# Audio encoder layer with token convolution, attention and expert routing

A Trainium2 kernel in raw Bass, and a series of changes to it. Each change is traced through the code, then its result is given.

The kernel first builds token rows by matmul over eight PSUM banks, then runs software-pipelined bodies from -2 to `B`, each of 96 steps, so that different stages of neighbouring sequences overlap. In a body the PE writes attention scores to `st_bank` (banks 0 to 2) and a second product to `mx_bank` (banks 3 to 5). ScalarE takes `Exp` of the scores into `probs`, and VectorE reduces the second product to row maxima. Side tasks listed in `FILLS` go through `misc` (bank 7) in the middle bodies and through several banks in the first and last. After the bodies, `run_slots` drives the engines over slots of routed rows in a ring of six, and counting semaphores such as `s_mx`, `s_red`, `s_free` and `s_in` hold all cross-engine order.

## The inputs

The reference program's inputs, by name, type and shape:

~~~text
x: float32 [16, 750, 23]
L0_tok_W: float32 [128, 115]
L0_tok_b: float32 [128]
L0_tok_gamma: float32 [128]
L0_tok_beta: float32 [128]
L0_attn_Wq: float32 [128, 128]
L0_attn_bq: float32 [128]
L0_attn_Wk: float32 [128, 128]
L0_attn_bk: float32 [128]
L0_attn_Wv: float32 [128, 128]
L0_attn_bv: float32 [128]
L0_attn_Wo: float32 [128, 128]
L0_attn_bo: float32 [128]
L0_ffn_Wr: float32 [128, 8]
L0_ffn_br: float32 [8]
L0_ffn_W1: float32 [8, 128, 512]
L0_ffn_b1: float32 [8, 512]
L0_ffn_W2: float32 [8, 512, 128]
L0_ffn_b2: float32 [8, 128]
~~~

## The kernel

This version passes the check below. Parts that the changes do not touch are left out, as marked.

~~~python
import concourse.bass as bass
from concourse import mybir
from contextlib import ExitStack
def audio_tower(
    nc: bass.Bass,
    x_t: bass.AP,
    tok_w: bass.AP,
    tok_b: bass.AP,
    gamma: bass.AP,
    beta: bass.AP,
    wq: bass.AP,
    bq: bass.AP,
    wk: bass.AP,
    bk: bass.AP,
    wv: bass.AP,
    bv: bass.AP,
    wo: bass.AP,
    bo: bass.AP,
    wr: bass.AP,
    br: bass.AP,
    w1: bass.AP,
    b1: bass.AP,
# ... lines 23 to 25 left out
):
# ... lines 27 to 29 left out
    ALU = mybir.AluOpType
    ACT = mybir.ActivationFunctionType
    AX = mybir.AxisListType
    FEAT, B, T = x_t.shape
    TAPS, D = tok_w.shape
    CONTEXT = TAPS // FEAT
    L = T - CONTEXT + 1
    HALF = L // 2
    H = 8
    DH = D // H
    NT = -(-L // D)
    LP = NT * D
    LAST = L - (NT - 1) * D
    GH = 4
    QUAD = 32
    E, _, HID = w1.shape
    JH = HID // D
    EPS = 1e-5
    SCALE = DH ** -0.5
    NTOK = B * L
    CAP = (-(-NTOK // D) + 1) * D
    DEAD = E * CAP
    SLOTS = (NTOK + E * (D - 1)) // D + 1
    ROUND = 6
    assert SLOTS <= 128
    FAR = 1 << 20
    ROW = 2 * D + 4
    ID, GATE = 2 * D, 2 * D + 1
    Q_PARTS = (0, 0, 1, 1, 0, 2)
    K_PARTS = (0, 1, 0, 1, 2, 0)
    KR = len(Q_PARTS) * DH
    KM = KR + 2
    STEPS = H * 2 * NT
    PASS = NT * GH
    GROUPS = STEPS // GH
    LEAD = 60
    PARTS = 1
    WEIGH_AT = (7, 11, 15, 19, 23, 27)
    OUT_AT = 4
    LN1_AT = (19, 21, 24, 25, 26, 28)
    LN2_AT = (40, 43, 45, 46, 48, 49)
    GATE_AT, H_AT = 73, (19, 26)
    T_AT, INV_AT, MULT_AT, BACK_AT, REST_AT = (55, 59, 6, 8), (66, 9), (85, 11), (12, 16), (24, 38)
    ROUTE_AT = (56, 57, 58, 60, 61, 63)
    RANK_AT = (78, 81, 82, 87, 89)
    LOAD1_AT = (26, 29, 32, 35, 38, 40, 46, 48, 50, 52, 54, 56)
    LOAD0_AT = (92, 94, 97, 99, 102, 104, 107, 109, 111, 114, 116, 118)
    SCATTER_AT = (0, 3, 6, 9, 12, 15)
    N_ST, N_MX, N_P = 3, 3, 3
    WIDE = 16
    CHUNKS = ((0, 1), (1, 3), (3, 6), (6, 9), (9, 12), (12, B))
    SPAN = B * T - (CONTEXT - 1)
    q_dram = nc.dram_tensor("q_parts_dram", (D, 3, L), bf16).ap()
    k_dram = nc.dram_tensor("k_parts_dram", (D, 3, L), bf16).ap()
    rows_dram = nc.dram_tensor("routed_rows_dram", (DEAD + D, ROW), fp32).ap()
    out_rows = out.rearrange("b t d -> (b t) d")
    ctx = ExitStack()
    with ctx:
        def sb(name, shape, dt=fp32):
            return ctx.enter_context(nc.sbuf_tensor(name, shape, dt))
        def sem(name):
            return ctx.enter_context(nc.semaphore(name))
        seq = sb("seq", [128, B * LP])
        RING, QW = N_P * GH * HALF, H * LP // 2
# ... lines 94 to 104 left out
        q_rest, k_rest = sb("q_rest", [128, L]), sb("k_rest", [128, L])
        q_part, k_part = sb("q_part", [128, 3, L], bf16), sb("k_part", [128, 3, L], bf16)
        h_t = sb("h_t", [128, LP])
        h_cur = sb("h_cur", [128, NT, D])
        xn_t = sb("xn_t", [128, LP])
        o_un = sb("o_un", [128, 2, LP])
        wo_t, bv_all, bo_t = (o_un[:, 0, D * n:D * (n + 1)] for n in range(3))
        merged_t = sb("merged_t", [128, LP])
        rows = sb("rows", [128, NT, ROW])
        half_max = sb("half_max", [128, STEPS])
        neg_max = sb("neg_max", [128, STEPS // 2])
        max_parts = sb("max_parts", [128, 2, NT, 2, GH], bf16)
        max_rows = [sb(f"max_rows{g}", [2 * GH, L], bf16) for g in range(2)]
        stats = sb("stats", [128, NT, 6])
        mv = sb("mv", [128, NT, 2])
        var_eps = sb("var_eps", [128, NT])
        m_diff, m_both, m_ss, m_half, m_mean, m_var = (sb(f"m_{n}", [128, NT]) for n in ("diff", "both", "ss", "half", "mean", "var"))
        n_diff, n_both, n_ss, n_half, n_mean, n_var = (sb(f"n_{n}", [128, NT]) for n in ("diff", "both", "ss", "half", "mean", "var"))
        rstd = sb("rstd", [128, NT])
# ... lines 124 to 169 left out
        W_ALL = B1 + JH
        w_sb = seq[:, 0:E * W_ALL].rearrange("p (e n) -> p e n", e=E)
        W_LAST = -(-E * W_ALL // LP)
        pad_row = sb("pad_row", [128, ROW])
        pad_i = sb("pad_i", [1, E], i32)
        region = sb("region", [128, E])
        lane = sb("lane", [128, 1])
        tiles_i = sb("tiles_i", [128, E], i32)
        count, tiles_f, tiles, cum, skip_e, zero_e, beyond, beyond_w = (sb(n, [128, E]) for n in (
            "count", "tiles_f", "tiles", "cum", "skip_e", "zero_e", "beyond", "beyond_w"))
        slot_e, slot_r, slot_r0 = sb("slot_e", [128, 1]), sb("slot_r", [128, 1]), sb("slot_r0", [128, 1])
        slot_e_i, slot_r_i = sb("slot_e_i", [1, 128], i32), sb("slot_r_i", [1, 128], i32)
        def of_ring(first, n):
            return p_ring[:, first:first + n]
        slot_rows = [of_ring(ROW * n, ROW) for n in range(ROUND)]
        slot_y = [of_ring(ROUND * ROW + D * n, D) for n in range(ROUND)]
        slot_xt = [of_ring(ROUND * (ROW + D) + D * n, D) for n in range(2)]
        slot_ht = [of_ring(ROUND * (ROW + D) + 2 * D + HID * n, HID) for n in range(2)]
        slot_w = [seq[:, W_ALL * n:W_ALL * (n + 1)] for n in (E, E + 1)] + [values[1][:, :, :, :].rearrange("p t h c -> p (t h c)")[:, 0:W_ALL]]
        slot_id = sb("slot_id", [128, ROUND], i32)
        N_W = len(slot_w)
        FRONT_BANKS, TAIL_BANKS = (0, 1, 2, 3, 4, 5, 6, 7), (7, 0, 1, 2, 3, 4, 5)
        psum = ctx.enter_context(nc.psum_tensor("psum", [128, 8, 512], fp32))
        st_bank = [psum[:, n, :] for n in range(N_ST)]
        mx_bank = [psum[:, N_ST + n, :] for n in range(N_MX)]
        o_bank = psum[:, 6, :]
        misc = psum[:, 7, :]
        misc_b = misc.bitcast(bf16)
        s_tokw = sem("s_tokw")
        s_tokb = sem("s_tokb")
        s_const = sem("s_const")
        s_w = sem("s_w")
        s_frames = [sem(f"s_frames{n}") for n in range(len(CHUNKS))]
        s_rest = [sem(f"s_rest{n}") for n in range(len(CHUNKS))]
        s_tok = sem("s_tok")
        s_tok_y = sem("s_tok_y")
        s_tok_st = sem("s_tok_st")
        s_bn_pow = sem("s_bn_pow")
# ... lines 208 to 228 left out
        s_mrow = sem("s_mrow")
        s_turn = sem("s_turn")
        s_rt = sem("s_rt")
        s_gate = sem("s_gate")
        s_gated = sem("s_gated")
        s_ids = sem("s_ids")
        s_rk = sem("s_rk")
        s_scat = sem("s_scat")
        s_tab = sem("s_tab")
        s_tab_t = sem("s_tab_t")
        s_pad = sem("s_pad")
        s_in = [sem(f"s_in{n}") for n in range(ROUND)]
        s_out = [sem(f"s_out{n}") for n in range(ROUND)]
        s_fx = sem("s_fx")
        s_fxt = sem("s_fxt")
        s_f1 = sem("s_f1")
        s_fr = sem("s_fr")
        s_fw = sem("s_fw")
        s_f2 = sem("s_f2")
# ... lines 248 to 255 left out
        FIRST_LOOP = 1
        FILLS = (("HTOK", 0, 9), ("HTOK", 1, 13), ("PROJ", 0, 17), ("PROJ", 1, 27), ("MAX1", 0, 41), ("XNT", 0, 46),
                 ("XNT", 1, 49), ("Q", 0, 53), ("Q", 1, 57), ("K", 0, 61), ("K", 1, 65), ("V", 0, 73),
                 ("RANK", 0, 77), ("V", 1, 85), ("MAX0", 0, 88))
        EMPTY_AT = {("HTOK", 0): 9, ("HTOK", 1): 14, ("MAX1", 0): 42, ("XNT", 0): 46, ("XNT", 1): 50,
                    ("Q", 0): (53, 54), ("Q", 1): (57, 58), ("K", 0): (61, 62), ("K", 1): (66, 70),
                    ("V", 0): 73, ("V", 1): 86, ("MAX0", 0): 88}
        STAGE = {"V": 2, "MAX1": 0, "HTOK": 2, "XNT": 2, "PROJ": -1, "Q": 2, "MAX0": 1, "K": 2, "RANK": -1}
        def live(i, ahead):
            return not isinstance(i, int) or 0 <= i + ahead < B
        def fills_before(i):
            def count(n):
                return sum(0 <= n + STAGE[name] < B for name, *_ in FILLS)
            if isinstance(i, int):
                return sum(count(n) for n in range(-2, i))
            return (i - FIRST_LOOP) * len(FILLS) + sum(count(n) for n in range(-2, FIRST_LOOP))
        def fill(i, task, part):
            k = 0
            for name, p, _ in FILLS:
                if (name, p) == (task, part):
                    return fills_before(i) + (k + 1)
                k += live(i, STAGE[name])
        def bank(i, task, part):
            n = fill(i, task, part) - fills_before(i) - 1
            if is_body(i, FIRST_BODY):
                return psum[:, n % len(FRONT_BANKS), :]
            if is_body(i, LAST_BODY):
                return psum[:, TAIL_BANKS[n % len(TAIL_BANKS)], :]
            return misc
        def bank_free(engine, i, task, part):
            ahead = {FIRST_BODY: len(FRONT_BANKS), LAST_BODY: len(TAIL_BANKS)}.get(i, 1)
            wait(engine, s_free, max(fill(i, task, part) - ahead, fills_before(i)))
        def in_turn(engine, i, task, part):
            if is_body(i, FIRST_BODY) or is_body(i, LAST_BODY):
                wait(engine, s_free, fill(i, task, part) - 1)
        def scores(i, s):
            return i * STEPS + (s + 1)
        def maximum_of(i, s):
            return (i, s + LEAD) if s + LEAD < STEPS else (i + 1, s + LEAD - STEPS)
        def run_bodies(engine, body):
            for i in range(-2, FIRST_LOOP):
                body(i, i % 2)
            for i in range(FIRST_LOOP, B + 1):
                body(i, i % 2)
        def run_slots(engine, ahead, turn):
            for s in range(ROUND):
                turn(s, s, 0)
            rounds = (SLOTS - ahead) // ROUND
            with engine.Fori(1, rounds) as v:
                for u in range(ROUND):
                    turn(v * ROUND + u, u, v)
            for s in range(rounds * ROUND, SLOTS):
                turn(s, s % ROUND, s // ROUND)
        ROUTES, RANKS, MERGED = 6, 4, 4
        TABLES = 11
        TURNS = 10
        def ln_done(b):
            return 3 + (b - 1) if b > 0 else 0
        def ln_p_done(b):
            return 3 + (b - 1) * (MERGED + 3) if b > 0 else 0
        def ln2_p_done(r):
            return r * (MERGED + 4)
        def later(s, n, r, k):
            return s + k, (n + k) % ROUND, r + (n + k) // ROUND
        FIRST_BODY, LAST_BODY = -2, B
        def is_body(i, number):
            return isinstance(i, int) and i == number
        def norm_rows(ops, dst, src, mean_var, r_root, counter):
            for t in range(NT):
                last = ops.tensor_scalar(dst(t), src(t), mean_var[:, t, 0:1], r_root[:, t:t + 1],
                                         ALU.subtract, ALU.mult)
            last.then_inc(counter, 1)
        def split(engine, ops, counts, i, name):
            full, rest, part, k = {"Q": (q_full, q_rest, q_part, 0), "K": (k_full, k_rest, k_part, 3)}[name]
            done = (i + 2) * 6 + k
            engine.wait_ge(s_free, fill(i, name, 1))
            ops.tensor_tensor(rest[:, :], full[:, :], part[:, 0, :], ALU.subtract).then_inc(s_split, 1)
            wait_apart(engine, s_split, done + 1, counts)
            ops.tensor_scalar(part[:, 1, :], rest[:, :], 1.0, None, ALU.mult).then_inc(s_split, 1)
            engine.wait_ge(s_split, done + 2)
            ops.tensor_tensor(part[:, 2, :], rest[:, :], part[:, 1, :], ALU.subtract).then_inc(s_split, 1)
        def pad_regions(engine, experts):
            engine.wait_ge(s_tab, 1)
            for e in experts:
                first = engine.value_load(pad_i[0:1, e:e + 1], min_val=0, max_val=DEAD - D)
                engine.dma_start(rows_dram[bass.ds(first, D), :], pad_row[:, :]).then_inc(s_pad, 16)
        def wait(engine, semaphore, value):
            if not isinstance(value, int) or value > 0:
                engine.wait_ge(semaphore, value)
        def wait_apart(engine, semaphore, value, counts):
            engine.wait_ge(semaphore, value)
            engine.sem_inc(counts, 1)
        def kn(kt):
            return LAST if kt == NT - 1 else D
        def step_of(s):
            p, kt, j = s // PASS, s % PASS // GH, s % GH
            return p // 2, p % 2, kt, GH * (p // 2) + j, j
        def load_patches(engine, c, low, high):
            t0, t1 = CHUNKS[c][0] * T, min(CHUNKS[c][1] * T, SPAN)
            taps = bass.AP(x_t.tensor, x_t.offset + low * B * T + t0, [[B * T, high - low], [1, CONTEXT], [1, t1 - t0]])
            engine.dma_start(patches[CONTEXT * low:CONTEXT * high, t0:t1], taps)\
                  .then_inc((s_frames if low == 0 else s_rest)[c], 16)
        def load_tok_w(engine, low, high):
            engine.dma_start(tok_w_sb[CONTEXT * low:CONTEXT * high, :],
                             tok_w.rearrange("(k f) d -> f k d", f=FEAT)[low:high, :, :]).then_inc(s_tokw, 16)
# ... lines 361 to 397 left out
            def store_k(i, part):
                if part == 0:
                    sp.wait_ge(s_free, fill(i, "K", 1))
                else:
                    sp.wait_ge(s_split, (i + 2) * 6 + part + 4)
                sp.dma_start(k_dram[:, part, :], k_part[:, part, :]).then_inc(s_k_w[part], 16)
# ... lines 404 to 413 left out
            def body(i, par):
                if live(i, 1):
                    wait(sp, s_st, i * STEPS if live(i, -1) else 0)
                    load_parts(1 - par, 1, "Q", (0, 1, 2), i, iter(LOAD1_AT))
                if live(i, 0):
                    sp.wait_ge(s_free, fill(i, "MAX1", 0))
                    for n in range(2):
                        sp.dma_start(q_rows[par][KR + n:KR + n + 1, GH:H, 0:L],
                                     max_rows[1][GH * n:GH * (n + 1), :]).then_inc(s_mrow, 16)
                if live(i, 1):
                    load_parts(1 - par, 1, "K", (0, 1, 2), i, iter(LOAD1_AT[6:]))
                if isinstance(i, int) and i == W_LAST + 2:
                    sp.wait_ge(s_ln2, W_LAST + 1)
                    sp.dma_start(w_sb[:, :, W1:W1 + HID], w1.rearrange("e p n -> p e n")).then_inc(s_w, 16)
                    for e in range(E):
                        sp.dma_start(w_sb[:, e, W2:W2 + HID].rearrange("p (j n) -> p j n", j=JH),
                                     w2[e].rearrange("(j p) n -> p j n", p=128)).then_inc(s_w, 16)
                    sp.dma_start(w_sb[:, :, B2:B2 + D], b2.partition_broadcast(128)).then_inc(s_w, 16)
                    sp.dma_start(w_sb[:, :, B1:B1 + JH], b1).then_inc(s_w, 16)
                if live(i, 2):
                    wait(sp, s_ld[1], (i + 2) * 192)
                    store_q(i, range(3 if is_body(i, FIRST_BODY) else 1))
                    store_k(i, 0)
                if live(i, 1):
                    sp.wait_ge(s_free, fill(i, "MAX0", 0))
                    for n in range(2):
                        sp.dma_start(q_rows[1 - par][KR + n:KR + n + 1, 0:GH, 0:L],
                                     max_rows[0][GH * n:GH * (n + 1), :]).then_inc(s_mrow, 16)
                if live(i, 2):
                    if not is_body(i, FIRST_BODY):
                        store_q(i, (1, 2))
                        store_k(i, 1)
                        store_k(i, 2)
                    if live(i, 0):
                        sp.wait_ge(s_st, scores(i, STEPS // 2 - 1))
                    load_first_heads(i, par)
# ... lines 450 to 454 left out
            def load_slot(s, n, r):
                if not isinstance(r, int) or r > 0:
                    sp.wait_ge(s_fy, s - (ROUND - 1))
                first = sp.value_load(slot_r_i[0:1, bass.ds(s, 1)], min_val=0, max_val=DEAD)
                sp.dma_start(slot_rows[n][:, :], rows_dram[bass.ds(first, D), :]).then_inc(s_in[n], 16)
# ... lines 460 to 593 left out
        def _(act):
# ... lines 595 to 597 left out
            for n in range(2 * B):
                b, half = n // 2, n % 2
                act.wait_ge(s_tok, n + 1)
                nc.scalar.activation(seq[:, b * LP + half * HALF:b * LP + (half + 1) * HALF],
                                     psum[:, n % 8, 0:HALF], ACT.Relu, bias=tok_b_sb[:, 0:1]).then_inc(s_tok_y, 1)
            act.wait_ge(s_tok_st, 2 * B + 5)
            act.wait_ge(s_vec_c, 1)
            def normed(b, k):
                last = nc.scalar.activation(h_t[:, HALF * k:HALF * (k + 1)], seq[:, bass.ds(b * LP + HALF * k, HALF)],
                                            ACT.Identity, bias=bn_shift[:, 0:1], scale=bn_scale[:, 0:1])
                if k == 1:
                    last.then_inc(s_ht, 1)
            normed(0, 0)
            normed(0, 1)
            def copy_out(i, name, part, dst):
                act.wait_ge(s_misc, fill(i, name, part))
                in_turn(act, i, name, part)
                if name == "HTOK":
                    nc.scalar.copy(h_wr[:, (i + 2) % 4, 3 * part:3 * (part + 1), :].rearrange("p t e -> p (t e)"),
                                   bank(i, name, part)[:, 3 * D:3 * D + 3 * E])
                nc.scalar.copy(dst, bank(i, name, part)[:, 0:3 * D]).then_inc(s_free, 1)
            def max_out(i, b, g, name):
                act.wait_ge(s_misc, fill(i, name, 0))
                wait(act, s_mrow, (b - 1) * 64 + 32 * (g + 1) if not isinstance(b, int) or b > 0 else 0)
                nc.scalar.copy(max_rows[g][:, :], misc_b[0:2 * GH, 0:L]).then_inc(s_free, 1)
            def q_or_k(i, name, half, k):
                full, part, bias, scale = {"Q": (q_full, q_part, bq4, SCALE), "K": (k_full, k_part, bk_sb, 1.0)}[name]
                dst = (full[:, :] if k == 0 else part[:, 0, :])[:, HALF * half:HALF * (half + 1)]
                if k == 0:
                    act.wait_ge(s_misc, fill(i, name, half))
                    in_turn(act, i, name, half)
                    if name == "Q":
                        wait(act, s_q_w, (i + 2) * 48)
                    else:
                        for n in range(3):
                            wait(act, s_k_w[n], (i + 2) * 16)
                last = nc.scalar.activation(dst, bank(i, name, half)[:, 0:HALF], ACT.Identity, bias=bias[:, 0:1], scale=scale)
                if k == 1:
                    last.then_inc(s_free, 1)
            def values_out(i, k):
                act.wait_ge(s_misc, fill(i, "V", k))
                in_turn(act, i, "V", k)
                nc.scalar.copy(values[(i + 2) % 3][:, 3 * k:3 * (k + 1), :, 0:DH],
                               bank(i, "V", k)[:, 0:3 * D].rearrange("p (t h d) -> p t h d", t=3, h=H)).then_inc(s_free, 1)
            def constants():
                act.wait_ge(s_cp, 2)
                nc.scalar.copy(wo_t, st_bank[0][:, 0:D]).then_inc(s_ca, 1)
                act.wait_ge(s_cp, 3)
                nc.scalar.copy(wo_wr[:, D:D + E], st_bank[2][:, 0:E])
                nc.scalar.copy(bo_t, mx_bank[0][:, 0:D]).then_inc(s_ca, 1)
            def body(i, par):
                if is_body(i, FIRST_BODY + 1):
                    constants()
                for s in range(STEPS):
                    if live(i, 0):
                        g, qh, kt, h, j = step_of(s)
                        G = s // GH
                        if j == 0:
                            wait(act, s_pv, i * GROUPS + (G - N_P + 1))
                        act.wait_ge(s_st, scores(i, s))
                        nc.scalar.activation(probs[0:kn(kt), G % N_P, j, :], st_bank[s % N_ST][0:kn(kt), 0:HALF],
                                             ACT.Exp).then_inc(s_exp, 1)
                    if s % PASS == OUT_AT:
                        b, p = (i, s // PASS - 1) if s >= PASS else (i - 1, 3)
                        if live(i, 0 if s >= PASS else -1):
                            act.wait_ge(s_pv, b * GROUPS + NT * (p + 1))
                            if p % 2 == 0:
                                wait(act, s_turn, (b - 1) * TURNS + 2 * p + 2 if b > 0 else 0)
                            nc.scalar.copy(o_un[:, p // 2, p % 2 * HALF:(p % 2 + 1) * HALF], o_bank[:, 0:HALF])\
                              .then_inc(s_o, 1)
                    if s == EMPTY_AT["MAX1", 0] and live(i, 0):
                        max_out(i, i, 1, "MAX1")
                    for part in range(2):
                        if s == EMPTY_AT["HTOK", part] and live(i, 2):
                            wait(act, s_ln_p, ln_p_done(i + 2))
                            copy_out(i, "HTOK", part, h_cur[:, 3 * part:3 * (part + 1), :].rearrange("p t d -> p (t d)"))
                        if s == EMPTY_AT["XNT", part] and live(i, 2):
                            copy_out(i, "XNT", part, xn_t[:, 3 * D * part:3 * D * (part + 1)])
                        for name in ("Q", "K"):
                            for k in range(2):
                                if s == EMPTY_AT[name, part][k] and live(i, 2):
                                    q_or_k(i, name, part, k)
                        if s == EMPTY_AT["V", part] and live(i, 2):
                            values_out(i, part)
                    if s == EMPTY_AT["MAX0", 0] and live(i, 1):
                        max_out(i, i + 1, 0, "MAX0")
                    if s == GATE_AT and live(i, -1):
                        act.wait_ge(s_gated, 3 * (i - 1) + 1)
                        nc.scalar.activation(g_exp[:, :], g_diff[:, :], ACT.Exp).then_inc(s_gate, 1)
                    if s in H_AT and live(i, 3):
                        normed(i + 3, H_AT.index(s))
# ... lines 689 to 700 left out
            def xt_evac(s, n):
                act.wait_ge(s_fx, s + 1)
                if not isinstance(s, int) or s >= 2:
                    act.wait_ge(s_f1, s - 1)
                nc.scalar.copy(slot_xt[n % 2][:, :], psum[:, n % 2, 0:D]).then_inc(s_fxt, 1)
            def act_turn(s, n, r):
                if not isinstance(s, int) or s + 1 < SLOTS:
                    xt_evac(s + 1, n + 1)
                relu(s, n)
# ... lines 710 to 712 left out
        def _(dve):
# ... lines 714 to 727 left out
            for n in range(2 * B):
                dve.wait_ge(s_tok_y, n + 1)
                b, half = n // 2, n % 2
                nc.vector.bn_stats(bn_stats[:, n, :],
                                   seq[:, b * LP + half * HALF:b * LP + (half + 1) * HALF]).then_inc(s_tok_st, 1)
            dve.wait_ge(s_tok_st, 2 * B)
            nc.vector.bn_aggr(bn_mv[:, :], bn_stats[:, :, :]).then_inc(s_tok_st, 1)
            dve.wait_ge(s_tok_st, 2 * B + 1)
            nc.vector.tensor_scalar(bn_var[:, :], bn_mv[:, 1:2], EPS, None, ALU.add).then_inc(s_tok_st, 1)
            dve.wait_ge(s_const, 16 * 18)
            nc.vector.tensor_scalar(bq4[:, :], bq_sb[:, :], SCALE, None, ALU.mult).then_inc(s_vec_c, 1)
            dve.wait_ge(s_tok, 2 * B)
            for n in range(2):
                nc.vector.memset(q_rows[n][0:KR, :, L:LP], 0.0)
            dve.wait_ge(s_cp, 1)
            nc.vector.tensor_tensor(wr_c[:, :], wr_sb[:, :], psum[:, 0, 0:E], ALU.subtract).then_inc(s_cw, 1)
            nc.vector.tensor_copy(bv_all, bv_sb[:, 0:1].to_broadcast([128, D])).then_inc(s_cw, 1)
            dve.wait_ge(s_bn_pow, 1)
# ... lines 746 to 751 left out
            def layer_stats(k, tiles_of, st, counter):
                op = nc.vector.bn_stats(st[:, k, :], tiles_of[:, k, 0:D])
                if k == NT - 1:
                    op.then_inc(counter, 1)
            def layer_moments(st, mean_var, out_var, counter, done):
                wait_apart(dve, counter, done + 1, s_apart_v)
                for t in range(NT):
                    last = nc.vector.bn_aggr(mean_var[:, t, :], st[:, t, :])
                last.then_inc(counter, 1)
                dve.wait_ge(counter, done + 2)
                nc.vector.tensor_scalar(out_var[:, :], mean_var[:, :, 1], EPS, None, ALU.add).then_inc(counter, 1)
            def maxima(b, g, n):
                k = 3 * g
                full = neg_max[:, 24 * g:24 * (g + 1)].rearrange("p (h t) -> p t h", h=GH)
                if n == 0:
                    dve.wait_ge(s_red, b * STEPS + STEPS // 2 * (g + 1))
                    nc.vector.tensor_reduce(neg_max[:, 24 * g:24 * (g + 1)],
                                            half_max[:, 48 * g:48 * (g + 1)].rearrange("p (n a) -> p n a", a=2),
                                            AX.X, ALU.max, negate=True).then_inc(s_max, 1)
                elif n == 1:
                    dve.wait_ge(s_max, b * 6 + (k + 1))
                    nc.vector.tensor_copy(max_parts[:, g, :, 0, :], full).then_inc(s_max, 1)
                else:
                    dve.wait_ge(s_max, b * 6 + (k + 2))
                    nc.vector.tensor_tensor(max_parts[:, g, :, 1, :], full, max_parts[:, g, :, 0, :], ALU.subtract)\
                      .then_inc(s_max, 1)
            def turn(r, g, k):
                first = LP // 2 * k
                dve.wait_ge(s_o, r * 4 + 2 * (g + 1))
                nc.vector.transpose(by_tok[:, g, first:first + LP // 2], o_un[:, g, first:first + LP // 2])\
                  .then_inc(s_turn, 1)
            def inverse(r, g):
                dve.wait_ge(s_turn, r * TURNS + 4 * g + 2)
                nc.vector.reciprocal(r_den[:, g, :], by_tok[:, g, :].rearrange("p (n c) -> p n c", c=QUAD)[:, :, DH])\
                  .then_inc(s_turn, 1)
# ... lines 787 to 792 left out
            def turn_back(r, k):
                dve.wait_ge(s_turn, r * TURNS + 8)
                first = LP // 2 * k
                nc.vector.transpose(merged_t[:, first:first + LP // 2], merged[:, first:first + LP // 2]).then_inc(s_turn, 1)
            def constants():
                dve.wait_ge(s_cp, 2)
                nc.vector.tensor_tensor(bo_all[:, :], bo_bc[:, :], st_bank[1][:, 0:D], ALU.add).then_inc(s_cv, 1)
                dve.wait_ge(s_cp, 4)
                nc.vector.tensor_copy(row_c[:, :], mx_bank[1][:, 0:E]).then_inc(s_cv, 1)
            def residual(i, r, k):
                dve.wait_ge(s_misc, fill(i, "PROJ", k))
                in_turn(dve, i, "PROJ", k)
                if k == 0:
                    dve.wait_ge(s_ln_p, ln_p_done(r + 1))
                    wait(dve, s_scat, r * (NT * 16))
                both = bank(i, "PROJ", k)[:, 0:3 * (D + E)].rearrange("p (t d) -> p t d", t=3)
                nc.vector.tensor_tensor(raw[:, 3 * k:3 * (k + 1), :], both[:, :, D:D + E],
                                        h_wr[:, r % 4, 3 * k:3 * (k + 1), :], ALU.add)
                nc.vector.tensor_tensor(
                    rows[:, 3 * k:3 * (k + 1), 0:D], both[:, :, 0:D],
                    seq[:, bass.ds(r * LP + 3 * D * k, 3 * D)].rearrange("p (t d) -> p t d", t=3), ALU.add)\
                    .then_inc(s_free, 1)
            def per(a):
                return a[:, :].unsqueeze(2).to_broadcast([128, NT, E])
            def router(i, r, k):
                if k == 1:
                    dve.wait_ge(s_ln2_p, ln2_p_done(r) + (MERGED + 3 if r < B - 1 else 3))
                    nc.vector.reduce_max(top[:, :], logits[:, :, :], AX.X).then_inc(s_rt, 1)
                elif k == 2:
                    dve.wait_ge(s_rt, r * ROUTES + 1)
# ... lines 823 to 828 left out
                elif k == 4:
                    dve.wait_ge(s_rt, r * ROUTES + 3)
                    nc.vector.reduce_max(best[:, :], scored2[:, :, :], AX.X).then_inc(s_rt, 1)
                elif k == 5:
                    dve.wait_ge(s_rt, r * ROUTES + 4)
# ... lines 834 to 839 left out
            def ranks(i, r, k):
# ... lines 841 to 847 left out
                elif k == 1:
                    dve.wait_ge(s_rk, r * RANKS + 1)
                    nc.vector.tensor_tensor(next_row[:, :], bank(i, "RANK", 0)[:, NT * E:(NT + 1) * E], next_row[:, :],
                                            ALU.add)\
                      .then_inc(s_free, 1)
                elif k == 2:
                    nc.vector.tensor_tensor(place1[:, :, :], place[:, :, :], onehot[:, 0:NT, :], ALU.mult)\
                      .then_inc(s_rk, 1)
                elif k == 3:
                    dve.wait_ge(s_rk, r * RANKS + 2)
                    nc.vector.reduce_sum(pos[:, :], place1[:, :, :], AX.X).then_inc(s_rk, 1)
                else:
                    dve.wait_ge(s_rk, r * RANKS + 3)
                    nc.vector.tensor_tensor(pos_i[:, :], pos[:, :], far[:, :], ALU.add).then_inc(s_rk, 1)
            def body(i, par):
                if is_body(i, FIRST_BODY + 1):
                    constants()
                for s in range(STEPS):
                    b, m = maximum_of(i, s)
                    if 0 <= b < B:
                        dve.wait_ge(s_mx, b * STEPS + (m + 1))
                        nc.vector.tensor_reduce(half_max[:, m:m + 1], mx_bank[m % N_MX][:, 0:HALF], AX.X, ALU.max)\
                          .then_inc(s_red, 1)
                    for g, at in ((1, STEPS - 1 - LEAD), (0, STEPS + STEPS // 2 - 1 - LEAD)):
                        if at <= s < at + 3 and live(i, 1 - g):
                            maxima(i + 1 - g, g, s - at)
                    for g, ahead in ((0, 0), (1, -1)):
                        if live(i, ahead):
                            if s in T_AT[2 * g:2 * g + 2]:
                                turn(i + ahead, g, T_AT.index(s) % 2)
                            if s == INV_AT[g]:
                                inverse(i + ahead, g)
                            if s == MULT_AT[g]:
                                normalise(i + ahead, g)
                    if s in BACK_AT and live(i, -1):
                        turn_back(i - 1, BACK_AT.index(s))
                    if s in LN1_AT and live(i, 2):
                        if s == LN1_AT[0]:
                            dve.wait_ge(s_free, fill(i, "HTOK", 1))
                            wait(dve, s_ln_p, ln_p_done(i + 2))
                        layer_stats(LN1_AT.index(s), h_cur, stats, s_ln)
                        if s == LN1_AT[-1] and is_body(i, FIRST_BODY):
                            layer_moments(stats, mv, var_eps, s_ln, 0)
                    if s == 33 and is_body(i, FIRST_BODY):
                        dve.wait_ge(s_ln_p, 1)
                        norm_rows(nc.vector, lambda t: xn[:, t, :], lambda t: h_cur[:, t, :], mv, rstd, s_ln_p)
                    if s in REST_AT and live(i, -1):
                        residual(i, i - 1, REST_AT.index(s))
                    if s in LN2_AT and live(i, -1):
                        if s == LN2_AT[0]:
                            dve.wait_ge(s_free, fill(i, "PROJ", 1))
                            wait(dve, s_ln2_p, ln2_p_done(i - 1))
                        layer_stats(LN2_AT.index(s), rows, stats2, s_ln2)
                        if s == LN2_AT[-1] and is_body(i, LAST_BODY):
                            layer_moments(stats2, mv2, var_eps2, s_ln2, B - 1)
                    if s == 72 and is_body(i, LAST_BODY):
                        dve.wait_ge(s_ln2_p, ln2_p_done(B - 1) + 3)
                        norm_rows(nc.vector, lambda t: rows[:, t, D:2 * D], lambda t: rows[:, t, 0:D],
                                  mv2, rstd2, s_ln2_p)
                    if s == 60 and is_body(i, FIRST_BODY):
                        split(dve, nc.vector, s_apart_v, i, "Q")
                        split(dve, nc.vector, s_apart_v, i, "K")
                    if s in ROUTE_AT and live(i, -1):
                        router(i, i - 1, ROUTE_AT.index(s) + 1)
                    if s in RANK_AT and live(i, -1):
                        ranks(i, i - 1, RANK_AT.index(s))
# ... lines 914 to 943 left out
            def expert_of(s):
                return dve.value_load(slot_e_i[0:1, bass.ds(s, 1)], min_val=0, max_val=E - 1)
            def weights(e, n):
                nc.vector.tensor_copy(slot_w[n % N_W].unsqueeze(1), w_sb[:, bass.ds(e, 1), :]).then_inc(s_fw, 1)
# ... lines 948 to 966 left out
        def _(pe):
            pe.wait_ge(s_tokw, 16 * 2)
            for n in range(2 * B):
# ... lines 970 to 976 left out
                nc.tensor.matmul(psum[:, n % 8, 0:HALF], tok_w_sb[:, :],
                                 patches[:, b * T + half * HALF:b * T + (half + 1) * HALF],
                                 start=True, stop=True).then_inc(s_tok, 1)
            pe.wait_ge(s_tok_y, 2 * B)
            pe.wait_ge(s_pool_c, 2)
            pe.wait_ge(s_vec_c, 1)
            pe.wait_ge(s_const, 16 * 18)
            pe.wait_ge(s_cw, 1)
            nc.tensor.matmul(psum[:, 0, 0:E], mean_w[:, :], wr_sb[:, :], start=True, stop=True).then_inc(s_cp, 1)
            pe.wait_ge(s_cw, 3)
            def quad(dst, weights, moving, start=True, stop=True):
                for n in range(0, dst.shape[0], QUAD):
                    m = min(QUAD, dst.shape[0] - n)
                    last = nc.tensor.matmul(dst[n:n + m], weights[:, n:n + m], moving, start=start, stop=stop)
                return last
            def transposes(to, part, src):
                for n in range(3):
                    last = nc.tensor.transpose(to[:, D * n:D * (n + 1)], src(3 * part + n), ident[:, :])
                return last
            def task(i, par, name, part):
                bank_free(pe, i, name, part)
                to = bank(i, name, part)
                if name == "V":
                    for n in range(3):
                        t = 3 * part + n
                        last = quad(to[:, D * n:D * (n + 1)], xn_t[:, D * t:D * (t + 1)], wv_sb[:, :])
                elif name in ("MAX0", "MAX1"):
                    g = int(name[3])
                    pe.wait_ge(s_max, (i + (1 - g)) * 6 + 3 * (g + 1))
                    for t in range(NT):
                        last = nc.tensor.transpose(misc_b[0:2 * GH, D * t:D * (t + 1)],
                                                   max_parts[:, g, t, :, :].rearrange("p a h -> p (a h)"), identb[:, :])
                elif name == "HTOK":
                    pe.wait_ge(s_ht, (i + 2) + 1)
                    last = transposes(to, part, lambda t: h_t[:, D * t:D * (t + 1)])
                    for n in range(3):
                        t = 3 * part + n
                        last = quad(to[:, 3 * D + E * n:3 * D + E * (n + 1)], h_t[:, D * t:D * (t + 1)], wr_c[:, :])
# ... lines 1015 to 1022 left out
                elif name in ("Q", "K"):
                    if name == "Q" and part == 0:
                        pe.wait_ge(s_free, fill(i, "XNT", 1))
                    for first, n in ((0, HALF // 2), (HALF // 2, HALF - HALF // 2)):
                        last = quad(to[:, first:first + n], (wq_sb if name == "Q" else wk_sb)[:, :],
# ... lines 1028 to 1036 left out
            def weigh(b, G, k):
# ... lines 1038 to 1040 left out
                if k == 0:
                    pe.wait_ge(s_exp, scores(b, GH * (G + 1) - 1))
                    if kt == 0:
                        wait(pe, s_o, b * 4 + p)
                for j in range(GH):
                    last = nc.tensor.matmul(o_bank[32 * j:32 * (j + 1), first:first + n],
# ... lines 1047 to 1051 left out
            def constants():
                nc.tensor.transpose(st_bank[0][:, 0:D], wo_wr[:, 0:D], ident[:, :])
                nc.tensor.matmul(st_bank[1][:, 0:D], bv_all, wo_wr[:, 0:D], start=True, stop=True).then_inc(s_cp, 1)
                pe.wait_ge(s_ca, 1)
                pe.wait_ge(s_cv, 1)
                nc.tensor.matmul(st_bank[2][:, 0:E], wo_t, wr_c[:, :], start=True, stop=True)
                nc.tensor.transpose(mx_bank[0][:, 0:D], bo_all[:, :], ident[:, :]).then_inc(s_cp, 1)
                pe.wait_ge(s_ca, 2)
                nc.tensor.matmul(mx_bank[1][:, 0:E], bo_t, wr_c[:, :], start=True, stop=True).then_inc(s_cp, 1)
            def body(i, par):
                if is_body(i, FIRST_BODY + 1):
                    pe.wait_ge(s_free, fills_before(i))
                    constants()
                if is_body(i, LAST_BODY):
                    pe.wait_ge(s_exp, B * STEPS)
                    pe.wait_ge(s_red, B * STEPS)
                for s in range(STEPS):
                    if live(i, 0):
                        g, qh, kt, h, j = step_of(s)
                        if s % 48 == 0:
                            pe.wait_ge(s_mrow, i * 64 + 32 * (g + 1))
                        wait(pe, s_exp, scores(i, s) - N_ST)
                        quad(st_bank[s % N_ST][0:kn(kt), 0:HALF], k_rows[par][0:KM, h, D * kt:D * kt + kn(kt)],
                             q_rows[par][0:KM, h, qh * HALF:(qh + 1) * HALF]).then_inc(s_st, 1)
                    b, m = maximum_of(i, s)
                    if 0 <= b < B:
                        h, t, half = m // 12, m % 12 // 2, m % 2
                        if m % 48 == 0:
                            pe.wait_ge(s_ld[m // 48], b * 192 + 192)
                        wait(pe, s_red, b * STEPS + (m + 1 - N_MX))
                        quad(mx_bank[m % N_MX][:, 0:HALF], q_rows[b % 2][0:KR, h, D * t:D * (t + 1)],
                             k_rows[b % 2][0:KR, h, half * HALF:(half + 1) * HALF]).then_inc(s_mx, 1)
                    for n, after in enumerate(WEIGH_AT):
                        p = (s - after) // PASS
                        if (s - after) % PASS == 0 and live(i, 0 if p >= 0 else -1):
                            weigh(i if p >= 0 else i - 1, p % 4 * NT + n // PARTS, n % PARTS)
                    for name, part, at in FILLS:
                        if s == at and live(i, STAGE[name]):
                            task(i, par, name, part)
            run_bodies(pe, body)
            pe.wait_ge(s_tab, 10)
            nc.tensor.transpose(misc[0:1, 0:D], slot_e[:, :], ident[:, :])
            nc.tensor.transpose(misc[0:1, D:2 * D], slot_r[:, :], ident[:, :]).then_inc(s_tab_t, 1)
            def x_t_slot(s, n, r):
                pe.wait_ge(s_in[n], r * 16 + 16)
                if not isinstance(s, int) or s >= 2:
                    pe.wait_ge(s_fxt, s - 1)
                nc.tensor.transpose(psum[:, n % 2, 0:D], slot_rows[n][:, D:2 * D], ident[:, :]).then_inc(s_fx, 1)
            def layer1(s, n):
                pe.wait_ge(s_fw, s + 1)
# ... lines 1102 to 1128 left out
def kernel(**inputs):
# ... lines 1130 to 1132 left out
    def a(name):
        return np.asarray(inputs[name])
# ... lines 1135 to 1146 left out
    args = [nc.dram_tensor(n, v.shape, mybir.dt.from_np(v.dtype), kind="ExternalInput").ap()
# ... lines 1148 to 1150 left out
    args.append(nc.dram_tensor("out_dram", shape, mybir.dt.float32, kind="ExternalOutput").ap())
# ... lines 1152 to 1154 left out
~~~

## The check

Each version is built for the chip and then run in the instruction-level simulator with its race detector on. The run must end, and the outputs must be finite and agree with the reference within bounds. A version can fail by a data race (a PSUM bank conflict among them), a semaphore race, a deadlock, NaN or inf, wrong values, a read of memory that it has not written, or a refusal by the build. The simulator fills memory that was never written with NaN and refuses most reads of bytes that still belong to an earlier tile.

## Change 1, to the kernel above

~~~diff
--- before.py
+++ after.py
@@ -76,6 +76,8 @@
     LOAD0_AT = (92, 94, 97, 99, 102, 104, 107, 109, 111, 114, 116, 118)
     SCATTER_AT = (0, 3, 6, 9, 12, 15)
     N_ST, N_MX, N_P = 3, 3, 3
+    BANK = 512
+    PIECES = (((0, BANK), (BANK, L)), ((0, 2 * BANK - L), (2 * BANK - L, L)))
     WIDE = 16
     CHUNKS = ((0, 1), (1, 3), (3, 6), (6, 9), (9, 12), (12, B))
     SPAN = B * T - (CONTEXT - 1)
@@ -111,7 +113,6 @@
         wo_t, bv_all, bo_t = (o_un[:, 0, D * n:D * (n + 1)] for n in range(3))
         merged_t = sb("merged_t", [128, LP])
         rows = sb("rows", [128, NT, ROW])
-        half_max = sb("half_max", [128, STEPS])
         neg_max = sb("neg_max", [128, STEPS // 2])
         max_parts = sb("max_parts", [128, 2, NT, 2, GH], bf16)
         max_rows = [sb(f"max_rows{g}", [2 * GH, L], bf16) for g in range(2)]
@@ -192,6 +193,7 @@
         psum = ctx.enter_context(nc.psum_tensor("psum", [128, 8, 512], fp32))
         st_bank = [psum[:, n, :] for n in range(N_ST)]
         mx_bank = [psum[:, N_ST + n, :] for n in range(N_MX)]
+        mx_rows = [psum[:, N_ST:N_ST + N_MX, :].rearrange("p n c -> p (n c)")[:, L * n:L * (n + 1)] for n in range(2)]
         o_bank = psum[:, 6, :]
         misc = psum[:, 7, :]
         misc_b = misc.bitcast(bf16)
@@ -761,18 +763,13 @@
                 dve.wait_ge(counter, done + 2)
                 nc.vector.tensor_scalar(out_var[:, :], mean_var[:, :, 1], EPS, None, ALU.add).then_inc(counter, 1)
             def maxima(b, g, n):
-                k = 3 * g
+                k = 2 * g
                 full = neg_max[:, 24 * g:24 * (g + 1)].rearrange("p (h t) -> p t h", h=GH)
                 if n == 0:
-                    dve.wait_ge(s_red, b * STEPS + STEPS // 2 * (g + 1))
-                    nc.vector.tensor_reduce(neg_max[:, 24 * g:24 * (g + 1)],
-                                            half_max[:, 48 * g:48 * (g + 1)].rearrange("p (n a) -> p n a", a=2),
-                                            AX.X, ALU.max, negate=True).then_inc(s_max, 1)
-                elif n == 1:
-                    dve.wait_ge(s_max, b * 6 + (k + 1))
+                    dve.wait_ge(s_red, b * (STEPS // 2) + STEPS // 4 * (g + 1))
                     nc.vector.tensor_copy(max_parts[:, g, :, 0, :], full).then_inc(s_max, 1)
                 else:
-                    dve.wait_ge(s_max, b * 6 + (k + 2))
+                    dve.wait_ge(s_max, b * 4 + (k + 1))
                     nc.vector.tensor_tensor(max_parts[:, g, :, 1, :], full, max_parts[:, g, :, 0, :], ALU.subtract)\
                       .then_inc(s_max, 1)
             def turn(r, g, k):
@@ -865,11 +862,13 @@
                 for s in range(STEPS):
                     b, m = maximum_of(i, s)
                     if 0 <= b < B:
-                        dve.wait_ge(s_mx, b * STEPS + (m + 1))
-                        nc.vector.tensor_reduce(half_max[:, m:m + 1], mx_bank[m % N_MX][:, 0:HALF], AX.X, ALU.max)\
-                          .then_inc(s_red, 1)
-                    for g, at in ((1, STEPS - 1 - LEAD), (0, STEPS + STEPS // 2 - 1 - LEAD)):
-                        if at <= s < at + 3 and live(i, 1 - g):
+                        q = m // 2
+                        if m % 2 == 1:
+                            dve.wait_ge(s_mx, b * STEPS + (m + 1))
+                            nc.vector.tensor_reduce(neg_max[:, q:q + 1], mx_rows[q % 2], AX.X, ALU.max, negate=True)\
+                              .then_inc(s_red, 1)
+                    for g, at in ((1, STEPS - LEAD), (0, STEPS + STEPS // 2 - LEAD)):
+                        if at <= s < at + 2 and live(i, 1 - g):
                             maxima(i + 1 - g, g, s - at)
                     for g, ahead in ((0, 0), (1, -1)):
                         if live(i, ahead):
@@ -1002,7 +1001,7 @@
                         last = quad(to[:, D * n:D * (n + 1)], xn_t[:, D * t:D * (t + 1)], wv_sb[:, :])
                 elif name in ("MAX0", "MAX1"):
                     g = int(name[3])
-                    pe.wait_ge(s_max, (i + (1 - g)) * 6 + 3 * (g + 1))
+                    pe.wait_ge(s_max, (i + (1 - g)) * 4 + 2 * (g + 1))
                     for t in range(NT):
                         last = nc.tensor.transpose(misc_b[0:2 * GH, D * t:D * (t + 1)],
                                                    max_parts[:, g, t, :, :].rearrange("p a h -> p (a h)"), identb[:, :])
@@ -1064,7 +1063,7 @@
                     constants()
                 if is_body(i, LAST_BODY):
                     pe.wait_ge(s_exp, B * STEPS)
-                    pe.wait_ge(s_red, B * STEPS)
+                    pe.wait_ge(s_red, B * STEPS // 2)
                 for s in range(STEPS):
                     if live(i, 0):
                         g, qh, kt, h, j = step_of(s)
@@ -1078,9 +1077,12 @@
                         h, t, half = m // 12, m % 12 // 2, m % 2
                         if m % 48 == 0:
                             pe.wait_ge(s_ld[m // 48], b * 192 + 192)
-                        wait(pe, s_red, b * STEPS + (m + 1 - N_MX))
-                        quad(mx_bank[m % N_MX][:, 0:HALF], q_rows[b % 2][0:KR, h, D * t:D * (t + 1)],
-                             k_rows[b % 2][0:KR, h, half * HALF:(half + 1) * HALF]).then_inc(s_mx, 1)
+                        q = m // 2
+                        k0, k1 = PIECES[q % 2][half]
+                        if half == 0:
+                            wait(pe, s_red, b * (STEPS // 2) + (q - 1))
+                        quad(mx_rows[q % 2][:, k0:k1], q_rows[b % 2][0:KR, h, D * t:D * (t + 1)],
+                             k_rows[b % 2][0:KR, h, k0:k1]).then_inc(s_mx, 1)
                     for n, after in enumerate(WEIGH_AT):
                         p = (s - after) // PASS
                         if (s - after) % PASS == 0 and live(i, 0 if p >= 0 else -1):
~~~

The change replaces the per-half maxima in `half_max` with one `tensor_reduce` per full row into `neg_max`, read from two `mx_rows` views spread over three PSUM banks. Two things are to be checked: whether the PE's writes to one `mx_rows` view stay apart from the DVE's read of the other in their shared bank, and whether every wait on `s_red` and `s_max` matches the new counts.

`mx_rows` flattens banks 3, 4 and 5 into 1536 columns. `m // 12` fixes `NT` at 6, so with `D` at 128, `L` is above 640 and at most 768. Row 0 takes bank 3 and the first `L - 512` columns of bank 4. Row 1 starts right behind it, and its first piece, `(0, 2 * BANK - L)`, ends where bank 4 ends. The rows share no byte, but they share bank 4.

For `b` 0, steps `m` 0 and 1 bring `s_mx` to 2, and the DVE then reads row 0, bank 4 included. At `m` 2 the PE has `q` 1, so `wait(pe, s_red, ...)` gets 0 and emits nothing, and no fill falls between those steps. `quad` writes bank 4 in all four quadrants during that read. The Trainium skill's page on PSUM makes two engines on one bank and quadrant collide whatever their bytes.

The counts do agree: `s_red` gains 48 per `b` against waits of 24 and 48, and `s_max` gains 4 against 2 and 4. The shared bank breaks the version.

Verdict: it fails with a data race.

Result: the version failed with a data race.

~~~text
PsumBankConflict: PSUM bank conflict (core 0): DVE READ(psum) and the earlier PE WRITE(psum) both use PSUM bank 4, partitions 0-31, and nothing orders them: the earlier instruction is PE instruction #169 and engine DVE is only synchronized with PE instructions through #168. Two engines may not access one 2048-byte PSUM bank within the same 32-partition quadrant at the same time, reads included and whether or not their bytes overlap (here partitions 0-31 on PE and 0-127 on DVE): the bank is one single-ported RAM per partition and the hardware does not arbitrate. On trn2 the NEFF runs to completion and NRT reports TRAINIUM_NC_ERROR_TYPE_PSUM_COLLISION (NRT_EXEC_COMPLETED_WITH_ERR, code 1004), a colliding read can return corrupted data and a colliding Activation or DVE write is mostly dropped; measured for every pairing of a PE write, an Activation read or write and a DVE read or write in one block, clean across quadrants and across banks. Order the two with a semaphore wait, or put them on different banks. (neuron-cc's scheduler fences such pairs, in a pass concourse does not run; Tile serializes the accesses to each PSUM bank.)
[cut]
~~~

## Change 2, to the kernel above

~~~diff
--- before.py
+++ after.py
@@ -235,6 +235,9 @@
         s_rk = sem("s_rk")
         s_scat = sem("s_scat")
         s_tab = sem("s_tab")
+        s_early = sem("s_early")
+        s_early_t = sem("s_early_t")
+        s_early_tab = sem("s_early_tab")
         s_tab_t = sem("s_tab_t")
         s_pad = sem("s_pad")
         s_in = [sem(f"s_in{n}") for n in range(ROUND)]
@@ -297,11 +300,13 @@
                 body(i, i % 2)
             for i in range(FIRST_LOOP, B + 1):
                 body(i, i % 2)
-        def run_slots(engine, ahead, turn):
-            for s in range(ROUND):
-                turn(s, s, 0)
+        def run_slots(engine, ahead, turn, behind=None):
+            for s in range(2 * ROUND):
+                turn(s, s % ROUND, s // ROUND)
+                if behind and s % ROUND == ROUND - 1:
+                    behind(s // ROUND)
             rounds = (SLOTS - ahead) // ROUND
-            with engine.Fori(1, rounds) as v:
+            with engine.Fori(2, rounds) as v:
                 for u in range(ROUND):
                     turn(v * ROUND + u, u, v)
             for s in range(rounds * ROUND, SLOTS):
~~~

The change declares three semaphores, gives `run_slots` an optional `behind` callback, and unrolls two rounds of slots in front of the `Fori` loop instead of one. Two things are to be checked: whether the unrolled rounds, the loop from 2 and the remainder together visit each slot below `SLOTS` exactly once, and whether each `turn` callback's waits are right for integer `s` with `r` equal to 1.

The unrolled part calls `turn` for slots 0 to 11. `Fori(2, rounds)` covers `v` from 2 to `rounds - 1`, which is slots 12 to `6 * rounds - 1`, and the last `range` covers `6 * rounds` to `SLOTS - 1`. `CHUNKS` puts `B` above 12 and six tiles put `L` above 640, so `SLOTS` is at least 66 and `rounds` at least 3 for any `ahead` up to 48; the ring itself has 6 slots. Each slot is visited once, in order. `behind` is `None` by default and is then skipped.

The former loop's trip at `v` 1 called `turn(6 + u, u, 1)`. The unrolled call passes `s % ROUND` equal to `u` and `s // ROUND` equal to 1, the same three values as integers. In `load_slot`, `r > 0` keeps the wait, at `s_fy` 1 to 6 for `s` 6 to 11, as the loop's trip at `v` 1 did. `x_t_slot` waits for 32 on `s_in[n]`, the second load of 16. The tests `s >= 2` and `s + 1 < SLOTS` are true here, as the symbolic branch was. On ScalarE, VectorE and the PE the last `range` of the former code already called `turn` with integers and `r` above 0, so that form is not new there, and every printed wait keeps its value.

Verdict: it passes the check.

Result: the version passed the check.

## Change 3, to the kernel above

~~~diff
--- before.py
+++ after.py
@@ -618,8 +618,9 @@
                 nc.scalar.copy(dst, bank(i, name, part)[:, 0:3 * D]).then_inc(s_free, 1)
             def max_out(i, b, g, name):
                 act.wait_ge(s_misc, fill(i, name, 0))
+                in_turn(act, i, name, 0)
                 wait(act, s_mrow, (b - 1) * 64 + 32 * (g + 1) if not isinstance(b, int) or b > 0 else 0)
-                nc.scalar.copy(max_rows[g][:, :], misc_b[0:2 * GH, 0:L]).then_inc(s_free, 1)
+                nc.scalar.copy(max_rows[g][:, :], bank(i, name, 0).bitcast(bf16)[0:2 * GH, 0:L]).then_inc(s_free, 1)
             def q_or_k(i, name, half, k):
                 full, part, bias, scale = {"Q": (q_full, q_part, bq4, SCALE), "K": (k_full, k_part, bk_sb, 1.0)}[name]
                 dst = (full[:, :] if k == 0 else part[:, 0, :])[:, HALF * half:HALF * (half + 1)]
@@ -643,7 +644,7 @@
                 act.wait_ge(s_cp, 2)
                 nc.scalar.copy(wo_t, st_bank[0][:, 0:D]).then_inc(s_ca, 1)
                 act.wait_ge(s_cp, 3)
-                nc.scalar.copy(wo_wr[:, D:D + E], st_bank[2][:, 0:E])
+                nc.scalar.copy(wo_wr[:, D:D + E], mx_bank[2][:, 0:E])
                 nc.scalar.copy(bo_t, mx_bank[0][:, 0:D]).then_inc(s_ca, 1)
             def body(i, par):
                 if is_body(i, FIRST_BODY + 1):
~~~

The change makes `max_out` read its bank through `bank(i, name, 0)` after an `in_turn` call, and makes the ScalarE `constants` copy `wo_wr[:, D:D + E]` from `mx_bank[2]`. Two things are to be checked: whether `bank(i, name, 0)` is the `misc_b` bank that `task` fills for `MAX0` and `MAX1`, and whether `mx_bank[2]` holds the PE's product of `wo_t` and `wr_c`.

`task` transposes the maxima into `misc_b` for `MAX0` and `MAX1` whatever the body. `bank` returns something other than `misc` only in body -2 and body `B`. `STAGE` gives `MAX1` 0 and `MAX0` 1, so `live` admits `MAX1` in bodies 0 to `B - 1` and `MAX0` in bodies -1 to `B - 2`. In all of these `bank(i, name, 0)` is `misc`, and `in_turn` emits no wait. This place holds.

In the PE's `constants`, the product of `wo_t` and `wr_c` goes to `st_bank[2]`, which is bank 2. ScalarE now reads `mx_bank[2]`, which is bank 5. The PE's `constants` writes banks 0 to 4 only. In body -2 the live fills are numbered `HTOK` 0 and 1, `XNT` 2 and 3, `Q` 4 and 5, so the second half of `Q` went to bank 5 and still lies there; `V` took banks 0 and 1.

`wo_wr[:, D:D + E]` therefore receives finite query projections in place of the router's projected weights. `residual` adds columns `D:D + E` of each projected block to `h_wr` to form `raw`, so tokens are routed by wrong numbers and the outputs are wrong.

Verdict: it gives wrong values.

Result: the version gave wrong values.

~~~text
output 0 (16, 746, 128): relative error 1.873e-01 (under 2e-2 is asked for); farthest at (15, 294, 23): 1.5282838344573975 for 0.5376614332199097
~~~
